# Layer 1 rotary buffers deepened, with the faded-state buffer moved onto the normalised-input tensor

A Trainium2 kernel in raw Bass, reviewed for correctness before it was run.

## The reference

~~~python
import numpy as np
import jax
import jax.numpy as jnp
def _softmax(x, axis=-1):
    return jax.nn.softmax(x, axis=axis)
def _gelu(x):
    return jax.nn.gelu(x, approximate=True)
def _silu(x):
    return jax.nn.silu(x)
def _sigmoid(x):
    return jax.nn.sigmoid(x)
def _layernorm(x, axis=-1, eps=1e-05):
    m = jnp.mean(x, axis=axis, keepdims=True)
    v = jnp.var(x, axis=axis, keepdims=True)
    return (x - m) / jnp.sqrt(v + eps)
def _scatter_add(tgt, idx, src, axis=0):
    return tgt.at[idx].add(src)
def _segment_sum(src, seg, n):
    return jax.ops.segment_sum(src, seg, n)
kernel_name = 'mk_prb_d2_jaxref_r8_b3cfeb'
def setup_inputs(seed: int=0):
    np.random.seed(seed)
    _w = jnp.asarray
    def _L0_attn_setup():
        import jax, jax.numpy as jnp
        import numpy as np
        N_HEADS = 16
        def _alibi_causal_mask(T, n_heads, dtype):
            slopes = (1.0 / jnp.power(2.0, jnp.arange(1, n_heads + 1, dtype=dtype)))[:, None, None]
            idx = jnp.arange(T)
            rel = (idx[None, :] - idx[:, None]).astype(dtype)
            alibi = jnp.tril(rel)
            causal = jnp.where(idx[None, :] > idx[:, None], -jnp.inf, 0.0).astype(dtype)
            return (alibi + causal)[None, :, :] * slopes
        key = jax.random.key(seed)
        ks = jax.random.split(key, 5)
        B, T, C = (2, 256, 128)
        scale = 0.02
        return {'x': jax.random.normal(ks[0], (B, T, C), dtype=jnp.float32), 'W_attn': jax.random.normal(ks[1], (C, 3 * C), dtype=jnp.float32) * scale, 'b_attn': jax.random.normal(ks[2], (3 * C,), dtype=jnp.float32) * scale, 'W_proj': jax.random.normal(ks[3], (C, C), dtype=jnp.float32) * scale, 'b_proj': jax.random.normal(ks[4], (C,), dtype=jnp.float32) * scale}
    _L0_attn_in = _L0_attn_setup()
    def _L0_ffn_setup():
        import jax, jax.numpy as jnp
        import numpy as np
        LN_EPS = 0.001
        EPS = 1e-05
        QB = 128.0
        def ste_round(x):
            return x + jax.lax.stop_gradient(jnp.round(x) - x)
        key = jax.random.key(seed)
        k1, k2 = jax.random.split(key)
        x = jax.random.normal(k1, (4, 1024, 128), dtype=jnp.float32)
        weight = jax.random.normal(k2, (128, 128), dtype=jnp.float32) * 0.02
        ln_gamma = jnp.ones((128,), dtype=jnp.float32)
        ln_beta = jnp.zeros((128,), dtype=jnp.float32)
        return {'x': x, 'weight': weight, 'ln_gamma': ln_gamma, 'ln_beta': ln_beta}
    _L0_ffn_in = _L0_ffn_setup()
    def _L1_attn_setup():
        import jax, jax.numpy as jnp
        import numpy as np
        B, S, DIM = (2, 1024, 128)
        NH, NKV, HD = (16, 4, 64)
        GROUPS = NH // NKV
        CHUNK = 128
        THETA = 10000.0
        def _slopes(h):
            return jnp.asarray([2.0 ** (-8.0 / h * (i + 1)) for i in range(h)], dtype=jnp.float32)
        def _rope_tables(s, d):
            inv = 1.0 / THETA ** (np.arange(0, d, 2, dtype=np.float64) / d)
            freqs = np.outer(np.arange(s, dtype=np.float64), inv)
            emb = np.concatenate([freqs, freqs], axis=-1)
            return (jnp.asarray(np.cos(emb), jnp.float32), jnp.asarray(np.sin(emb), jnp.float32))
        def _apply_rope(x, cos, sin):
            x1, x2 = jnp.split(x, 2, axis=-1)
            rot = jnp.concatenate([-x2, x1], axis=-1)
            return x * cos + rot * sin
        def _lightning_attn(q, k, v, slopes, chunk):
            b, h, s, d = q.shape
            nc = s // chunk
            t = jnp.arange(chunk, dtype=jnp.float32)
            sl = slopes[:, None, None]
            mask = jnp.where(t[:, None] >= t[None, :], jnp.exp(-sl * (t[:, None] - t[None, :])), 0.0)
            q_dec = jnp.exp(-slopes[:, None] * (t + 1.0))[..., None]
            k_dec = jnp.exp(-slopes[:, None] * (chunk - 1.0 - t))[..., None]
            blk_dec = jnp.exp(-slopes * chunk)[None, :, None, None]
            def to_chunks(x):
                return x.reshape(b, h, nc, chunk, d).transpose(2, 0, 1, 3, 4)
            qc, kc, vc = (to_chunks(q), to_chunks(k), to_chunks(v))
            def step(kv, inp):
                qi, ki, vi = inp
                scores = jnp.einsum('bhtd,bhsd->bhts', qi, ki) * mask
                o = jnp.einsum('bhts,bhsd->bhtd', scores, vi) + jnp.einsum('bhtd,bhde->bhte', qi * q_dec, kv)
                kv = blk_dec * kv + jnp.einsum('bhtd,bhte->bhde', ki * k_dec, vi)
                return (kv, o)
            kv0 = jnp.zeros((b, h, d, d), q.dtype)
            _, outs = jax.lax.scan(step, kv0, (qc, kc, vc))
            return outs.transpose(1, 2, 0, 3, 4).reshape(b, h, s, d)
        key = jax.random.key(seed)
        k0, k1, k2, k3, k4 = jax.random.split(key, 5)
        x = jax.random.normal(k0, (B, S, DIM), jnp.float32)
        Wq = jax.random.normal(k1, (NH * HD, DIM), jnp.float32) * 0.02
        Wk = jax.random.normal(k2, (NKV * HD, DIM), jnp.float32) * 0.02
        Wv = jax.random.normal(k3, (NKV * HD, DIM), jnp.float32) * 0.02
        Wo = jax.random.normal(k4, (DIM, NH * HD), jnp.float32) * 0.02
        return {'x': x, 'Wq': Wq, 'Wk': Wk, 'Wv': Wv, 'Wo': Wo}
    _L1_attn_in = _L1_attn_setup()
    def _L1_ffn_setup():
        import jax, jax.numpy as jnp
        import numpy as np
        B, S, D, O, E, R = (8, 256, 128, 128, 8, 4)
        TOP_K = 2
        SCALING = 4.0 / 4.0
        key = jax.random.key(seed)
        k0, k1, k2, k3, k4 = jax.random.split(key, 5)
        hidden_states = jax.random.normal(k0, (B, S, D), dtype=jnp.float32)
        W_lin = jax.random.normal(k1, (O, D), dtype=jnp.float32) * 0.02
        b_lin = jnp.zeros((O,), dtype=jnp.float32)
        gate_w = jax.random.normal(k2, (E, D), dtype=jnp.float32) * 0.02
        left = jax.random.normal(k3, (E, D, R), dtype=jnp.float32) * 0.02
        right = jax.random.normal(k4, (E, R, O), dtype=jnp.float32) * 0.02
        return {'hidden_states': hidden_states, 'W_lin': W_lin, 'b_lin': b_lin, 'gate_w': gate_w, 'left': left, 'right': right}
    _L1_ffn_in = _L1_ffn_setup()
    _d = {'L0_attn_x': _L0_attn_in['x'], 'L0_attn_W_attn': _L0_attn_in['W_attn'], 'L0_attn_b_attn': _L0_attn_in['b_attn'], 'L0_attn_W_proj': _L0_attn_in['W_proj'], 'L0_attn_b_proj': _L0_attn_in['b_proj'], 'L0_ffn_weight': _L0_ffn_in['weight'], 'L0_ffn_ln_gamma': _L0_ffn_in['ln_gamma'], 'L0_ffn_ln_beta': _L0_ffn_in['ln_beta'], 'L1_attn_Wq': _L1_attn_in['Wq'], 'L1_attn_Wk': _L1_attn_in['Wk'], 'L1_attn_Wv': _L1_attn_in['Wv'], 'L1_attn_Wo': _L1_attn_in['Wo'], 'L1_ffn_W_lin': _L1_ffn_in['W_lin'], 'L1_ffn_b_lin': _L1_ffn_in['b_lin'], 'L1_ffn_gate_w': _L1_ffn_in['gate_w'], 'L1_ffn_left': _L1_ffn_in['left'], 'L1_ffn_right': _L1_ffn_in['right']}
    _x0 = _d['L0_attn_x']
    _d['L0_attn_x'] = jax.random.normal(jax.random.fold_in(jax.random.key(seed), 1), (2, 1024, 128), dtype=_x0.dtype)
    del _x0
    return _d
def reference(L0_attn_x, L0_attn_W_attn, L0_attn_b_attn, L0_attn_W_proj, L0_attn_b_proj, L0_ffn_weight, L0_ffn_ln_gamma, L0_ffn_ln_beta, L1_attn_Wq, L1_attn_Wk, L1_attn_Wv, L1_attn_Wo, L1_ffn_W_lin, L1_ffn_b_lin, L1_ffn_gate_w, L1_ffn_left, L1_ffn_right):
    def _L0_attn_ref(x, W_attn, b_attn, W_proj, b_proj):
        import jax, jax.numpy as jnp
        import numpy as np
        N_HEADS = 16
        def _alibi_causal_mask(T, n_heads, dtype):
            slopes = (1.0 / jnp.power(2.0, jnp.arange(1, n_heads + 1, dtype=dtype)))[:, None, None]
            idx = jnp.arange(T)
            rel = (idx[None, :] - idx[:, None]).astype(dtype)
            alibi = jnp.tril(rel)
            causal = jnp.where(idx[None, :] > idx[:, None], -jnp.inf, 0.0).astype(dtype)
            return (alibi + causal)[None, :, :] * slopes
        B, T, C = x.shape
        H = N_HEADS
        D = C // H
        qkv = x @ W_attn + b_attn
        q, k, v = jnp.split(qkv, 3, axis=-1)
        q = q.reshape(B, T, H, D).transpose(0, 2, 1, 3)
        k = k.reshape(B, T, H, D).transpose(0, 2, 1, 3)
        v = v.reshape(B, T, H, D).transpose(0, 2, 1, 3)
        att = jnp.einsum('bhtd,bhsd->bhts', q, k) / jnp.sqrt(jnp.asarray(D, x.dtype))
        att = att + _alibi_causal_mask(T, H, x.dtype)[None]
        att = jax.nn.softmax(att, axis=-1)
        y = jnp.einsum('bhts,bhsd->bhtd', att, v)
        y = y.transpose(0, 2, 1, 3).reshape(B, T, C)
        return y @ W_proj + b_proj
    def _L0_ffn_ref(x, weight, ln_gamma, ln_beta):
        import jax, jax.numpy as jnp
        import numpy as np
        LN_EPS = 0.001
        EPS = 1e-05
        QB = 128.0
        def ste_round(x):
            return x + jax.lax.stop_gradient(jnp.round(x) - x)
        mu = jnp.mean(x, axis=-1, keepdims=True)
        var = jnp.var(x, axis=-1, keepdims=True)
        xn = (x - mu) * jax.lax.rsqrt(var + LN_EPS) * ln_gamma + ln_beta
        beta = jnp.mean(jnp.abs(weight))
        w_q = jnp.clip(ste_round(weight / (beta + EPS)), -1.0, 1.0)
        gamma = jnp.max(jnp.abs(xn))
        xq = jnp.clip(xn * QB / gamma, -QB + EPS, QB - EPS)
        y = jnp.einsum('bsd,du->bsu', xq, w_q)
        return y * (gamma * beta / QB)
    def _L1_attn_ref(x, Wq, Wk, Wv, Wo):
        import jax, jax.numpy as jnp
        import numpy as np
        B, S, DIM = (2, 1024, 128)
        NH, NKV, HD = (16, 4, 64)
        GROUPS = NH // NKV
        CHUNK = 128
        THETA = 10000.0
        def _slopes(h):
            return jnp.asarray([2.0 ** (-8.0 / h * (i + 1)) for i in range(h)], dtype=jnp.float32)
        def _rope_tables(s, d):
            inv = 1.0 / THETA ** (np.arange(0, d, 2, dtype=np.float64) / d)
            freqs = np.outer(np.arange(s, dtype=np.float64), inv)
            emb = np.concatenate([freqs, freqs], axis=-1)
            return (jnp.asarray(np.cos(emb), jnp.float32), jnp.asarray(np.sin(emb), jnp.float32))
        def _apply_rope(x, cos, sin):
            x1, x2 = jnp.split(x, 2, axis=-1)
            rot = jnp.concatenate([-x2, x1], axis=-1)
            return x * cos + rot * sin
        def _lightning_attn(q, k, v, slopes, chunk):
            b, h, s, d = q.shape
            nc = s // chunk
            t = jnp.arange(chunk, dtype=jnp.float32)
            sl = slopes[:, None, None]
            mask = jnp.where(t[:, None] >= t[None, :], jnp.exp(-sl * (t[:, None] - t[None, :])), 0.0)
            q_dec = jnp.exp(-slopes[:, None] * (t + 1.0))[..., None]
            k_dec = jnp.exp(-slopes[:, None] * (chunk - 1.0 - t))[..., None]
            blk_dec = jnp.exp(-slopes * chunk)[None, :, None, None]
            def to_chunks(x):
                return x.reshape(b, h, nc, chunk, d).transpose(2, 0, 1, 3, 4)
            qc, kc, vc = (to_chunks(q), to_chunks(k), to_chunks(v))
            def step(kv, inp):
                qi, ki, vi = inp
                scores = jnp.einsum('bhtd,bhsd->bhts', qi, ki) * mask
                o = jnp.einsum('bhts,bhsd->bhtd', scores, vi) + jnp.einsum('bhtd,bhde->bhte', qi * q_dec, kv)
                kv = blk_dec * kv + jnp.einsum('bhtd,bhte->bhde', ki * k_dec, vi)
                return (kv, o)
            kv0 = jnp.zeros((b, h, d, d), q.dtype)
            _, outs = jax.lax.scan(step, kv0, (qc, kc, vc))
            return outs.transpose(1, 2, 0, 3, 4).reshape(b, h, s, d)
        b, s, _ = x.shape
        q = (x @ Wq.T).reshape(b, s, NH, HD).transpose(0, 2, 1, 3)
        k = (x @ Wk.T).reshape(b, s, NKV, HD).transpose(0, 2, 1, 3)
        v = (x @ Wv.T).reshape(b, s, NKV, HD).transpose(0, 2, 1, 3)
        cos, sin = _rope_tables(s, HD)
        q = _apply_rope(q, cos, sin)
        k = _apply_rope(k, cos, sin)
        k = jnp.repeat(k, GROUPS, axis=1)
        v = jnp.repeat(v, GROUPS, axis=1)
        out = _lightning_attn(q, k, v, _slopes(NH), CHUNK)
        out = out.transpose(0, 2, 1, 3).reshape(b, s, NH * HD)
        return out @ Wo.T
    def _L1_ffn_ref(hidden_states, W_lin, b_lin, gate_w, left, right):
        import jax, jax.numpy as jnp
        import numpy as np
        B, S, D, O, E, R = (8, 256, 128, 128, 8, 4)
        TOP_K = 2
        SCALING = 4.0 / 4.0
        bsz, seq, d_in = hidden_states.shape
        x = hidden_states.reshape(-1, d_in)
        logits = x @ gate_w.T
        scores = jax.nn.softmax(logits, axis=-1)
        weights, idx = jax.lax.top_k(scores, TOP_K)
        base = x @ W_lin.T + b_lin
        left_sel = left[idx]
        right_sel = right[idx]
        t = jnp.einsum('nd,nkdr->nkr', x, left_sel)
        out_k = jnp.einsum('nkr,nkro->nko', t, right_sel)
        lora = jnp.sum(weights[..., None] * out_k, axis=1) * SCALING
        return (base + lora).reshape(bsz, seq, -1)
    x = L0_attn_x
    xn = _layernorm(x, axis=-1)
    x = x + _L0_attn_ref(xn, L0_attn_W_attn, L0_attn_b_attn, L0_attn_W_proj, L0_attn_b_proj) + _L0_ffn_ref(xn, L0_ffn_weight, L0_ffn_ln_gamma, L0_ffn_ln_beta)
    xn = _layernorm(x, axis=-1)
    x = x + _L1_attn_ref(xn, L1_attn_Wq, L1_attn_Wk, L1_attn_Wv, L1_attn_Wo) + _L1_ffn_ref(xn, L1_ffn_W_lin, L1_ffn_b_lin, L1_ffn_gate_w, L1_ffn_left, L1_ffn_right)
    return x
_drawn_inputs = setup_inputs
def setup_inputs(seed=0):
    import zlib
    import numpy as np
    out = dict(_drawn_inputs(seed))
    spreads = {'L0_ffn_ln_gamma': (1.0, 0.2), 'L0_ffn_ln_beta': (0.0, 0.474), 'L1_ffn_b_lin': (0.0, 0.1)}
    factors = {'L0_attn_W_attn': 5.699,
     'L0_attn_b_attn': 8.0,
     'L0_attn_W_proj': 5.06,
     'L0_attn_b_proj': 2.756,
     'L1_ffn_gate_w': 8.0,
     'L1_ffn_left': 8.0,
     'L1_ffn_right': 8.0}
    for name, (base, spread) in spreads.items():
        noise = np.random.default_rng([zlib.crc32(name.encode()), seed]).standard_normal(out[name].shape)
        drawn = base * np.exp(spread * noise) if base else spread * noise
        out[name] = jnp.asarray(drawn.astype(out[name].dtype))
    for name, factor in factors.items():
        out[name] = (out[name] * factor).astype(out[name].dtype)
    return out
~~~

## The kernel before

This version passed the check below.

Parts that the change does not touch are left out, as marked.

~~~python
from contextlib import ExitStack
import concourse.bass as bass
from concourse import mybir
F32 = mybir.dt.float32
BF16 = mybir.dt.bfloat16
F32R = mybir.dt.float32r
ALU = mybir.AluOpType
ACT = mybir.ActivationFunctionType
AX = mybir.AxisListType
RED = bass.bass_isa.ReduceOp
P = 128
B, T, C = 2, 1024, 128
NT = B * T // P
TPB = T // P
SPAN = 512
NSPAN = B * T // SPAN
TPS = SPAN // P
H0, D0 = 16, 8
GH = 4
NG = H0 // GH
GROUPS = [(b, g) for b in range(B) for g in range(NG)]
ALIBI_ROWS = 4
QK_ROWS = 9 * D0
MAX_K = 96
EXP_K = MAX_K + 3
VW = 16
STRIP = 32
H1, KV1, D1 = 16, 4, 64
HPG = H1 // KV1
QT = H1 * D1 // P
NCH = B * T // P
PROJ = 2 + QT
PROJ_OF = [range(0, 3), range(3, 7), range(7, PROJ), range(0)]
SIN_SLOTS, TURN_SLOTS = 2, 3
E1, R1, TOPK = 8, 4, 2
GL = E1 + E1 * R1
WCOLS = {}
_at = 0
for _name, _n in [("ident", P), ("attn", 3 * C), ("bq", 1), ("bk", 1), ("bv", C), ("lng", 1), ("lnb", 1),
                  ("bproj", 1), ("ffn0", C), ("proj", C), ("q1", H1 * D1),
                  ("k1", KV1 * D1), ("v1", KV1 * D1), ("wo1", QT * C), ("lin1", C),
                  ("gl1", GL), ("blin", 1)]:
    WCOLS[_name] = (_at, _at + _n)
    _at += _n
NW = _at
FRONT = WCOLS["q1"][0]
CCOLS = {}
_at = 0
for _name, _n in [("cos", T), ("sin", T), ("decay", H1 * P), ("qdec", QT * P), ("kdec", H1),
                  ("blkdec", 2 * QT)]:
    CCOLS[_name] = (_at, _at + _n)
    _at += _n
NC_ = _at
UNITS = [(0, [(0, 0, 512)]), (0, [(1, 1, 384), (3, 3, 128)]), (0, [(2, 2, 256)]),
         (1, [(0, 4, 512)]), (1, [(1, 4, 512)]), (1, [(2, 4, 512)]), (1, [(3, 4, 512)]),
         (1, [(4, 4, 512)]), (1, [(5, 5, 384), (7, 7, 128)]), (1, [(6, 6, 256)])]
NU = len(UNITS)
NSTEP = NU * len(GROUPS)
UNIT_W = [sum(n for _, _, n in segs) for _, segs in UNITS]
MAXU = [[(h, a, 0)] + ([(h, b_, a + 1)] if b_ is not None else [])
        for h in range(GH) for a, b_ in ((7, None), (6, 0), (5, 1), (4, 2))]
MAXU += [[(h, 3, 0), (h + 1, 3, 4)] for h in (0, 2)]
NMAX = len(MAXU)
EARLY = 5
P_SLOTS = 3
ST_BANKS = 3
OP_SLOTS = 3
FIRST_ITEMS = 24
ITEM_RATE = 2.5
LEAD = 16
TAIL_STEP = NSTEP - LEAD + 2
def item_stream():
    out = []
    for n in range(len(GROUPS)):
        for u in range(NMAX):
            out.append(("max", n, u))
            if u == 1 and n:
                out.append(("turn", n - 1, 0))
    out += [("xn2T", b, 0) for b in range(B)] + [("turn", len(GROUPS) - 1, 0)]
    return out, out + [("yt", 0, 0), ("yt", 0, 1), ("yt", 1, 0), ("yT", 0, 0), ("yt", 1, 1), ("proj", 0, 0),
                       ("yT", 1, 0), ("back", 0, 0), ("proj", 1, 0), ("back", 1, 0), ("xn1T", 0, 0)]
MAIN_ITEMS, ITEMS = item_stream()
TURN_AT = {n: k for k, (kind, n, _) in enumerate(ITEMS) if kind == "turn"}
ITEM_AT = {(kind, n): k for k, (kind, n, u) in enumerate(ITEMS) if u == 0}
TRI = []
for _s in range(NSTEP):
    TRI.append((TRI[-1] if TRI else 0) + sum(i0 == j for j, i0, _ in UNITS[_s % NU][1]))
TAIL = len(ITEMS) - len(MAIN_ITEMS)
LN1_STEP = TAIL_STEP + TAIL
def items_of_step(s):
    def upto(s):
        return min(len(MAIN_ITEMS), FIRST_ITEMS + int(ITEM_RATE * s), (s + LEAD) * len(MAIN_ITEMS) // NSTEP) \
            + (TAIL if s == NSTEP - 1 else min(TAIL - 1, max(0, s - TAIL_STEP)))
    return range(upto(s - 1) if s else 0, upto(s))
def step_of(k):
    return next(s for s in range(NSTEP) if k in items_of_step(s))
X2_STEP = NU
FFN_STEP = step_of(len(MAIN_ITEMS) - 1) + 1
def build(nc, x, w, wright, consts, alibi_q, alibi_k, masks, out):
    alibi_q, alibi_k, masks = (v.bitcast(BF16) for v in (alibi_q, alibi_k, masks))
    with ExitStack() as ctx:
        def sb(name, shape, dt=F32, c=ctx):
            return c.enter_context(nc.sbuf_tensor(name, shape, dt))
        def sem(name):
            return ctx.enter_context(nc.semaphore(name))
        PS = ctx.enter_context(nc.psum_tensor("PS", [P, 8, 512], F32))
        x_sb = sb("x_sb", [P, NT, C])
        w_sb = sb("w_sb", [P, NW])
        c_sb = sb("c_sb", [P, NC_])
        right_sb = sb("right_sb", [E1 * R1, C])
        W = {n: w_sb[:, a:b] for n, (a, b) in WCOLS.items()}
        K = {n: c_sb[:, a:b] for n, (a, b) in CCOLS.items()}
        xn = sb("xn", [P, NT, C])
        xnT = sb("xnT", [P, B * T])
        stats = sb("stats", [P, NT, 6])
        mv = sb("mv", [P, NT, 2])
        std = sb("std", [P, NT])
        rstd = sb("rstd", [P, NT])
        rstd2 = sb("rstd2", [P, NT])
        l0 = ExitStack()
        xn2T = sb("xn2T", [P, B * T], c=l0)
        split = ExitStack()
        part_a = sb("part_a", [P, NSPAN, 3, SPAN], BF16, split)
        rest = sb("rest", [P, NSPAN, SPAN], F32, split)
        part_b = sb("part_b", [P, 2, 3, T], BF16, split)
        split.close()
        yacc = sb("yacc", [P, len(GROUPS), T], F32, l0)
        mrow = sb("mrow", [P, 2, T], BF16, l0)
        sT = sb("sT", [P, 2, SPAN], F32, l0)
        y = xnT[:, T:2 * T].rearrange("p (a n c) -> p a n c", n=TPS, c=C)
        yT = xn[:, TPB:NT, :].rearrange("p (a n) c -> p a (n c)", a=2)
        wq_a, wq_b, wq_c = xn[:, 0, :], xn[:, 1, :], W["ffn0"]
        vaug = sb("vaug", [P, NT, H0, VW], F32, l0)
        q_op = sb("q_op", [P, OP_SLOTS, GH, T], BF16, l0)
        k_op = sb("k_op", [P, OP_SLOTS, GH, T], BF16, l0)
        prob = sb("prob", [P, P_SLOTS, GH, SPAN], F32, l0)
        pmax = sb("pmax", [P, NMAX, TPB], F32, l0)
        rmax = sb("rmax", [P, GH, TPB], F32, l0)
        rleft = sb("rleft", [P, 2, GH, TPB], F32, l0)
        mpart = sb("mpart", [P, TPB, GH, 3], BF16, l0)
        rden = sb("rden", [P, 2, TPS * GH], F32, l0)
        masks_sb = sb("masks_sb", [P, 2, P], BF16, l0)
        ident_b, causal_b = masks_sb[:, 0, :], masks_sb[:, 1, :]
        small = sb("small", [P, 8], F32, l0)
        l0.close()
        l1 = ExitStack()
        twT = xn[0:E1 * R1, TPB:NT, :].rearrange("p (s n) c -> p s (n c)", s=2)
        oT = sb("oT", [P, 2, QT, SPAN], F32, l1)
        faded = sb("faded", [P, QT, P], F32, l1)
        fT = sb("fT", [P, SPAN], F32, l1)
        vdec = sb("vdec", [P, 2, KV1, HPG, D1], F32, l1)
        vk = sb("vk", [P, 2, 2 * KV1 * D1], F32, l1)
        by_sin = sb("by_sin", [P, SIN_SLOTS, SPAN], F32, l1)
        turned = sb("turned", [P, TURN_SLOTS, SPAN], F32, l1)
        qr = sb("qr", [P, 2, QT, SPAN], F32, l1)
        kr = sb("kr", [P, 2, 2, SPAN], F32, l1)
        q_hi = sb("q_hi", [P, 2, QT, P], F32R, l1)
        q_lo = sb("q_lo", [P, 2, QT, P], F32R, l1)
        k_hi = sb("k_hi", [P, 2, 2, 2, P], F32R, l1)
        k_lo = sb("k_lo", [P, 2, 2, 2, P], F32R, l1)
        qd = sb("qd", [P, 2, QT, P], F32, l1)
        sm = sb("sm", [P, 4, SPAN], F32, l1)
        state = sb("state", [P, 2, QT, P], F32, l1)
        l1.close()
        spare, taken = oT[:, 1, :, :].rearrange("p k t -> p (k t)"), [0]
        def of_spare(n, c):
            taken[0] += n * c
            return spare[:, taken[0] - n * c:taken[0]].rearrange("p (n c) -> p n c", n=n)
        gl_sb, ex = of_spare(NT, GL), of_spare(NT, E1)
        sc = of_spare(NT, 2 * E1)
        kept, top, col = of_spare(NT, 2 * E1), of_spare(NT, 8), of_spare(3, NT)
        tw = w_sb[:, WCOLS["attn"][0]:WCOLS["attn"][0] + NT * E1 * R1].rearrange("p (n c) -> p n c", n=NT)
        q_scr = nc.dram_tensor("q_scr", [B, H0, 3 * D0, T], BF16, kind="Internal").ap()
        k_scr = nc.dram_tensor("k_scr", [B, H0, 5 * D0, T], BF16, kind="Internal").ap()
        s_front = sem("s_front")
        s_masks = sem("s_masks")
        s_big = sem("s_big")
        s_x = [sem(f"s_x{i}") for i in range(NSPAN)]
        dve = sem("dve")
        s_clear = sem("s_clear")
        s_var = sem("s_var")
        s_std = sem("s_std")
        s_xn = sem("s_xn")
        fillA, freeA = sem("fillA"), sem("freeA")
        fillD, freeD = sem("fillD"), sem("freeD")
        s_bq = sem("s_bq")
        s_part = [sem(f"s_part{i}") for i in range(3)]
        s_left = sem("s_left")
        s_unit, s_unit_used = sem("s_unit"), sem("s_unit_used")
        s_scr = [sem(f"s_scr{i}") for i in range(B)]
        s_rstd2 = sem("s_rstd2")
        s_xn2 = sem("s_xn2")
        s_kconst = sem("s_kconst")
        s_op = [sem(f"s_op{i}") for i in range(OP_SLOTS)]
        s_vaug = sem("s_vaug")
        s_gmax = sem("s_gmax")
        s_gall = sem("s_gall")
        s_ffn = sem("s_ffn")
        s_clip = sem("s_clip")
        s_item, s_item_used = sem("s_item"), sem("s_item_used")
        s_mpart = sem("s_mpart")
        s_mop = [sem(f"s_mop{i}") for i in range(2)]
        s_st = sem("s_st")
        s_exp = sem("s_exp")
        s_tri = sem("s_tri")
        s_pv = sem("s_pv")
        s_acc = sem("s_acc")
        s_out = sem("s_out")
        s_glx = sem("s_glx"); s_ex = sem("s_ex"); s_tw = sem("s_tw")
        s_zero = sem("s_zero")
        s_pj, s_pj_free = sem("s_pj"), sem("s_pj_free")
        s_turned = [sem(f"s_turned{i}") for i in range(TURN_SLOTS)]
        s_qr = sem("s_qr"); s_kr = sem("s_kr"); s_hi, s_lo = sem("s_hi"), sem("s_lo")
        s_z, s_zf = sem("s_z"), sem("s_zf")
        s_vd = sem("s_vd"); s_qd = sem("s_qd")
        s_sc, s_sm = sem("s_sc"), sem("s_sm")
        s_kv = sem("s_kv")
        s_state, s_faded = sem("s_state"), sem("s_faded")
        s_o, s_oT = sem("s_o"), sem("s_oT")
        RA, RD = [], []
        FIRST = range(NSPAN // B)
        RA += [("xnT", i) for i in FIRST] + [(name, i) for i in FIRST for name in "qk"]
        RD += [("v", i) for i in FIRST]
        SECOND = range(NSPAN // B, NSPAN)
        UB = [("xnT", i) for i in SECOND] + [(name, i) for i in SECOND for name in "qk"] + [("v", i) for i in SECOND]
        UB_AT = {n: k for k, n in enumerate(UB)}
        def parts_of(k):
            if k < NSPAN:
                return part_a[:, k, :, :]
            t = SPAN * ((k - NSPAN) // 2)
            return part_b[:, k % 2, :, t:t + SPAN]
        A1 = len(RA)
        D1_ = len(RD)
        RD += [("yt", i, g) for i in SECOND for g in range(NG)] + [("back", i) for i in SECOND]
        for i in SECOND:
            RA += [("yT", i), ("proj", i)]
        POST = []
        for i, ms in zip(SECOND, (range(0, 3), range(0))):
            POST += [("yt", i, g) for g in range(NG)] + [("p", 0, m) for m in ms]
        i, j = SECOND
        POST += [("yT", i), ("p", 0, 3), ("p", 0, 4), ("proj", i), ("yT", j), ("p", 0, 5), ("back", i), ("p", 0, 6),
                 ("proj", j), ("p", 0, 7), ("back", j), ("p", 0, 8), ("p", 0, 9)]
        PJ = [("p", 0, m) for m in range(PROJ)]
        GATE_CHUNK = 1
        Z = [("vk", 0)]
        for c in range(NCH):
            i, ch = divmod(c, TPS)
            if i + 1 < NSPAN:
                PJ += [("p", i + 1, m) for m in PROJ_OF[ch]]
            if ch == 0 and i:
                Z.append(("out", i - 1))
            if ch == 1 and i:
                PJ.append(("back", i - 1))
            if c == GATE_CHUNK:
                PJ += [("gl", j) for j in range(NSPAN)]
                Z += [("xn1T", j) for j in SECOND]
            if ch == TPS - 1:
                Z.append(("twT", i))
            if c + 1 < NCH:
                Z.append(("vk", c + 1))
        Z.append(("out", NSPAN - 1))
        PJ.append(("back", NSPAN - 1))
        PJ_at = {n: k for k, n in enumerate(PJ)}
        Z_at = {n: k for k, n in enumerate(Z)}
        def sums(c):
            return c - c // TPB
        def later(c):
            return c - (c + TPB - 1) // TPB
        def fades(c):
            return c - (c + TPB - 1) // TPB - c // TPB
        def states(c):
            return 2 * sums(c)
        def bank_a(k):
            return (k % 4, 4) if k < A1 else (2 + k % 2, 2)
        def wait_rotated(engine, n):
            i, m = divmod(n, PROJ)
            engine.wait_ge(s_kr, 2 * i + min(m, 2))
            if QT * i + max(m - 2, 0):
                engine.wait_ge(s_qr, QT * i + max(m - 2, 0))
        A_at = {n: i for i, n in enumerate(RA)}
        D_at = {n: i for i, n in enumerate(RD)}
        block = ctx.enter_context(nc.Block())
        OP_EACH = 16 * (1 + 2 * GH)
        SCR_EACH = 16 * 8 * NSPAN // B
        @block.sync
        def _(sp):
            xt = x.rearrange("(n p) c -> p n c", p=P)
            for i in range(NSPAN):
                sp.dma_start(x_sb[:, TPS * i:TPS * i + TPS, :], xt[:, TPS * i:TPS * i + TPS, :]).then_inc(s_x[i], 16)
                if i == 0:
                    sp.dma_start(w_sb[:, 0:FRONT], w[:, 0:FRONT]).then_inc(s_front, 16)
            sp.dma_start(masks_sb[:, :, :], masks).then_inc(s_masks, 16)
            def store(b, n, a, src, cs):
                for at in ((a,) if n == 0 or a == 2 else (a, a + 3)):
                    dst = (q_scr, k_scr)[n][b, :, D0 * at:D0 * at + D0, cs]
                    sp.dma_start(dst, src).then_inc(s_scr[b], 16)
            def load_ops(n):
                b, g = GROUPS[n]
                slot = n % OP_SLOTS
                if n >= OP_SLOTS:
                    sp.wait_ge(s_st, GH * NU * (n - OP_SLOTS + 1))
                if n % NG == 0:
                    sp.wait_ge(s_scr[b], SCR_EACH)
                sp.dma_start(q_op[0:ALIBI_ROWS, slot, :, :],
                             alibi_q[g * GH:g * GH + GH].rearrange("h r t -> r h t")).then_inc(s_op[slot], 16)
                for h in range(GH):
                    hh = g * GH + h
                    sp.dma_start(q_op[ALIBI_ROWS:ALIBI_ROWS + QK_ROWS, slot, h, :],
                                 q_scr[b, hh].rearrange("(o r) t -> o r t", o=1).broadcast_to([3, 3 * D0, T])).then_inc(s_op[slot], 16)
                    parts = k_scr[b, hh]
                    windows = bass.AP(tensor=parts.tensor, offset=parts.offset, ap=[[D0 * T, 3], [T, 3 * D0], [1, T]])
                    sp.dma_start(k_op[ALIBI_ROWS:ALIBI_ROWS + QK_ROWS, slot, h, :], windows).then_inc(s_op[slot], 16)
            def load_m(n):
                slot = n % OP_SLOTS
                sp.wait_ge(s_item_used, TURN_AT[n] + 1)
                for h in range(GH):
                    sp.dma_start(q_op[MAX_K:MAX_K + 3, slot, h, :],
                                 mrow[MAX_K + 3 * h:MAX_K + 3 * h + 3, n % 2, :]).then_inc(s_mop[n % 2], 16)
            def store_parts(ks):
                for k in ks:
                    i, n = divmod(k, 2)
                    b, half = divmod(i, 2)
                    for a in range(3):
                        sp.wait_ge(s_part[a], k + 1)
                        store(b, n, a, parts_of(k)[:, a, :], slice(SPAN * half, SPAN * half + SPAN))
            store_parts(range(NSPAN))
            sp.wait_ge(s_clear, 2)
            for r0, r1, k0 in ((0, ALIBI_ROWS, 0), (MAX_K, EXP_K, ALIBI_ROWS)):
                rows = alibi_k[k0:k0 + r1 - r0].rearrange("r (o t) -> r o t", o=1)
                sp.dma_start(k_op[r0:r1, :, :, :].rearrange("r s h t -> r (s h) t"),
                             rows.broadcast_to([r1 - r0, OP_SLOTS * GH, T])).then_inc(s_kconst, 16)
            for n in range(OP_SLOTS):
                load_ops(n)
            store_parts(range(NSPAN, 2 * NSPAN))
            load_m(0)
            sp.dma_start(w_sb[:, FRONT:], w[:, FRONT:]).then_inc(s_big, 16)
            sp.dma_start(c_sb[:, :], consts).then_inc(s_big, 16)
            sp.dma_start(right_sb[:, :], wright).then_inc(s_big, 16)
            load_m(1)
            for n in range(2, len(GROUPS)):
                if n + 1 < len(GROUPS):
                    load_ops(n + 1)
                load_m(n)
            ot = out.rearrange("(n p) c -> p n c", p=P)
            def turn_halves(i, ms):
                if i == NSPAN:
                    return
                for m in ms:
                    n = PROJ * i + m
                    sp.wait_ge(s_pj_free, PJ_at[("p", i, m)] + 1)
                    if n >= TURN_SLOTS:
                        wait_rotated(sp, n - TURN_SLOTS + 1)
                    for odd in range(2):
                        sp.dma_start(turned[odd:P:2, n % TURN_SLOTS, :], by_sin[1 - odd:P:2, n % SIN_SLOTS, :]).then_inc(s_turned[n % TURN_SLOTS], 16)
            def store_out(i):
                sp.wait_ge(s_pj_free, PJ_at[("back", i)] + 1)
# ... lines 357 to 366 left out
        def _(pe):
# ... lines 368 to 380 left out
            for i in FIRST:
                ps = unit_a(("xnT", i))
                pe.wait_ge(s_xn, TPS * (i + 1))
                for j in range(TPS):
                    last = tr(ps[:, P * j:P * j + P], xn[:, TPS * i + j, :], W["ident"])
                last.then_inc(fillA, 1)
            for i in FIRST:
# ... lines 388 to 400 left out
            def item(k):
# ... lines 402 to 423 left out
                elif kind != "turn":
# ... lines 425 to 445 left out
                    else:
# ... lines 447 to 450 left out
                        for j in range(TPB):
                            last = tr(o[:, j // TPS, P * (j % TPS):P * (j % TPS) + P], xn[:, TPB * n + j, :], W["ident"])
                    last.then_inc(s_item, 1)
                else:
# ... lines 455 to 491 left out
            def unit_b(k):
# ... lines 493 to 498 left out
                if name == "xnT":
                    pe.wait_ge(s_xn, TPS * (i + 1))
                    for j in range(TPS):
                        last = tr(ps[:, P * j:P * j + P], xn[:, TPS * i + j, :], W["ident"])
                else:
                    pe.wait_ge(s_unit_used, UB_AT["xnT", i] + 1)
# ... lines 505 to 626 left out
            def span_out(i):
# ... lines 628 to 632 left out
                pe.wait_ge(s_oT, 2 * TPS * (i + 1))
                for kt in range(QT):
                    last = mm(ps, W["wo1"][:, C * kt:C * kt + C], oT[:, i % 2, kt, :], start=False, stop=(kt == QT - 1))
                last.then_inc(s_z, 1)
            def span_back(i):
# ... lines 638 to 642 left out
            def turn_late(i):
                ps = bank7(("xn1T", i))
                pe.wait_ge(s_xn, NT + TPS * (i + 1))
                for j in range(TPS):
                    last = tr(ps[:, P * j:P * j + P], xn[:, TPS * i + j, :], W["ident"])
                last.then_inc(s_z, 1)
            def gate(i):
# ... lines 650 to 706 left out
        def _(v):
# ... lines 708 to 730 left out
            def normalise(b, turn):
# ... lines 732 to 734 left out
                for i in range(TPB * b, TPB * b + TPB):
                    vec.tensor_scalar(xn[:, i, :], x_sb[:, i, :], mv[:, i, 0:1], rstd[:, i:i + 1],
                                      ALU.subtract, ALU.mult).then_inc(s_xn, 1)
            def wait_d(name):
# ... lines 739 to 919 left out
            def rope(i, ms):
                if i == NSPAN:
                    return
                for m in ms:
# ... lines 924 to 933 left out
                    note(vec.tensor_tensor(dst, PS[:, k % 2, :], K["cos"][:, t], ALU.mult))
                    if n >= SIN_SLOTS:
                        q, slot = divmod(n - SIN_SLOTS, TURN_SLOTS)
                        v.wait_ge(s_turned[slot], 32 * (q + 1))
                    vec.tensor_tensor(by_sin[:, n % SIN_SLOTS, :], PS[:, k % 2, :], K["sin"][:, t],
                                      ALU.mult).then_inc(s_pj_free, 1)
            def masked(c, g):
# ... lines 941 to 959 left out
            def advance(c):
# ... lines 961 to 966 left out
                for q in range(2):
# ... lines 968 to 972 left out
                    else:
                        vec.tensor_tensor(dst, new, faded[rows, :, rows], ALU.add).then_inc(s_state, 1)
            def span_back(i):
                k = PJ_at[("back", i)]
# ... lines 977 to 1008 left out
        def _(a):
# ... lines 1010 to 1074 left out
            def high_parts(c):
# ... lines 1076 to 1079 left out
                if ch == 0:
                    a.wait_ge(s_kr, 2 * (i + 1))
                    a.wait_ge(s_qr, QT * (i + 1))
                if c >= 2:
                    a.wait_ge(s_sc, KV1 * (c - 1))
# ... lines 1085 to 1142 left out
        def _(g_):
# ... lines 1144 to 1156 left out
            def normalise_again(j):
                if j == 0:
                    g_.wait_ge(s_rstd2, 1)
                    g_.wait_ge(s_unit, UB_AT["xnT", SECOND[-1]] + 1)
                po.tensor_scalar(xn[:, j, :], xn[:, j, :], rstd2[:, j:j + 1], None, ALU.mult).then_inc(s_xn2, 1)
            def whole_sums():
                g_.wait_ge(s_gmax, 1)
# ... lines 1164 to 1182 left out
            def rotate(i, ms):
                if i == NSPAN:
                    return
                for m in ms:
                    n = PROJ * i + m
                    g_.wait_ge(s_turned[n % TURN_SLOTS], 32 * (n // TURN_SLOTS + 1))
                    dst, done = (kr[:, i % 2, m, :], s_kr) if m < 2 else (qr[:, i % 2, m - 2, :], s_qr)
                    po.tensor_tensor(dst, dst, turned[:, n % TURN_SLOTS, :], ALU.add).then_inc(done, 1)
            def fade_q(c):
                if c % TPB == 0:
                    return
                i, ch = divmod(c, TPS)
                g_.wait_ge(s_qr, QT * (i + 1))
                if c >= 2:
                    g_.wait_ge(s_o, 2 * (c - 1))
                po.tensor_tensor(qd[:, c % 2, :, :], qr[:, i % 2, :, P * ch:P * ch + P],
                                 K["qdec"].rearrange("p (k t) -> p k t", k=QT), ALU.mult).then_inc(s_qd, 1)
            def fade_v(c):
                if c % TPB == TPB - 1:
# ... lines 1202 to 1210 left out
            def fade_state(c):
                if c % TPB in (0, TPB - 1):
                    return
                g_.wait_ge(s_state, states(c))
                fade = K["blkdec"].rearrange("p (m o) -> p m o", o=1).broadcast_to([P, 2 * QT, D1])
                po.tensor_tensor(faded[:, :, :].rearrange("p k (q e) -> p (k q) e", q=2),
                                 state[:, c % 2, :, :].rearrange("p k (q e) -> p (k q) e", q=2), fade, ALU.mult).then_inc(s_faded, 1)
            rotate(0, range(PROJ))
# ... lines 1219 to 1230 left out
def _tile_heads():
    import numpy as np
    return np.arange(H1).reshape(KV1 // 2, 2, HPG).transpose(0, 2, 1).reshape(QT, 2)
def _layer_1_constants():
    import numpy as np
    inv = 1.0 / 10000.0 ** (np.arange(0, D1, 2, dtype=np.float64) / D1)
    angle = np.outer(inv, np.arange(T, dtype=np.float64))
    cos = np.tile(np.repeat(np.cos(angle), 2, axis=0), (2, 1))
    sin = np.sin(angle)
    sin = np.tile(np.stack([sin, -sin], axis=1).reshape(D1, T), (2, 1))
# ... lines 1241 to 1244 left out
    tiles = _tile_heads()
    qdec = np.concatenate([np.repeat(np.exp(-slope[tiles[k]][:, None] * (t + 1.0)), D1, axis=0) for k in range(QT)], axis=1)
    kdec = np.exp(-slope[None, :] * (P - 1.0 - t)[:, None])
    blkdec = np.broadcast_to(np.exp(-slope * P)[tiles].reshape(1, -1), (P, 2 * QT))
    parts = {"cos": cos, "sin": sin, "decay": decay, "qdec": qdec, "kdec": kdec, "blkdec": blkdec, }
    return np.concatenate([parts[n].astype(np.float32) for n in CCOLS], axis=1)
# ... lines 1251 to 1261 left out
def kernel(**inputs):
# ... lines 1263 to 1272 left out
    parts = {
        "ident": np.eye(P, dtype=np.float32), "attn": a["L0_attn_W_attn"], "proj": a["L0_attn_W_proj"], "ffn0": a["L0_ffn_weight"],
        "q1": by_tile(paired(wq, H1)).T, "k1": paired(wk, KV1).T, "v1": wv.T,
        "wo1": by_tile(wo.T).reshape(QT, P, C).transpose(1, 0, 2).reshape(P, QT * C),
        "lin1": a["L1_ffn_W_lin"].T,
        "gl1": np.concatenate([a["L1_ffn_gate_w"].T, a["L1_ffn_left"].transpose(1, 0, 2).reshape(C, E1 * R1)], axis=1),
# ... lines 1279 to 1290 left out
    args = [nc.dram_tensor(n, v.shape, mybir.dt.from_np(v.dtype), kind="ExternalInput").ap() for n, v in arrays.items()]
    args.append(nc.dram_tensor("out_dram", (B * T, C), F32, kind="ExternalOutput").ap())
# ... lines 1293 to 1296 left out
~~~

## The change

The change gives the layer 1 rotary pipeline more room. `by_sin` goes from two slots to three and `turned` from three to four, so the projections, the partition-swapping DMAs and the GpSimd adds can run further apart. SBUF is almost full, so the 4 KiB per partition this costs comes from `faded`. That buffer becomes a view of the first eight tiles of `xn`, which are idle once batch 0 has been transposed for layer 1.

~~~diff
--- before.py
+++ after.py
@@ -30,9 +30,9 @@
 QT = H1 * D1 // P
 NCH = B * T // P
 PROJ = 2 + QT
 PROJ_OF = [range(0, 3), range(3, 7), range(7, PROJ), range(0)]
-SIN_SLOTS, TURN_SLOTS = 2, 3
+SIN_SLOTS, TURN_SLOTS = 3, 4
 E1, R1, TOPK = 8, 4, 2
 GL = E1 + E1 * R1
 WCOLS = {}
 _at = 0
@@ -143,11 +143,11 @@
         ident_b, causal_b = masks_sb[:, 0, :], masks_sb[:, 1, :]
         small = sb("small", [P, 8], F32, l0)
         l0.close()
         l1 = ExitStack()
+        faded = xn[:, 0:QT, :]
         twT = xn[0:E1 * R1, TPB:NT, :].rearrange("p (s n) c -> p s (n c)", s=2)
         oT = sb("oT", [P, 2, QT, SPAN], F32, l1)
-        faded = sb("faded", [P, QT, P], F32, l1)
         fT = sb("fT", [P, SPAN], F32, l1)
         vdec = sb("vdec", [P, 2, KV1, HPG, D1], F32, l1)
         vk = sb("vk", [P, 2, 2 * KV1 * D1], F32, l1)
         by_sin = sb("by_sin", [P, SIN_SLOTS, SPAN], F32, l1)
~~~

## The check

The check is the build for the chip, then a run in the instruction-level simulator with its race detector on. The run must end, and the outputs must be finite and agree with the reference within bounds. The ways it can end:

A. it passes
B. a data race: two accesses to the same memory (SBUF, PSUM or DRAM) that nothing orders, a PSUM bank conflict among them
C. a semaphore race: a wait that different increments can meet, or an increment or clear that is not ordered with a wait and can change what the wait sees
D. deadlock or hang: instructions wait on each other for ever, whether the build finds the cycle, the simulator stops, or the run times out
E. NaN or inf turns up in an output or on the way
F. wrong values: finite, but they differ from the reference by more than the check allows
G. a read of memory that was never written or still holds another tile's data, or an access out of bounds
H. the build refuses the kernel: no space, an operand or instruction that the hardware rules do not allow, or a check of the builder such as low-precision accumulation
I. the chip stops the program with an error

## The review, before the run

**Space.** Dropping `faded` frees 8·128·4 = 4096 B per partition. One more slot in each of `by_sin` and `turned` costs 2·2048 B. The `l1` total stays at 151552 B, so the build should still fit.

**`faded` on `xn[:, 0:QT, :]`.** The shape is unchanged at [128, 8, 128], and the view slices and rearranges as before.
- The last layer 1 reader of these tiles is the PE transpose item `("xn1T", 0, 0)`. The other `xn` views in layer 1, `twT` and the late `xn1T` spans, use tiles 8 to 15.
- The first write is `fade_state(1)`, which waits `s_state >= 2`. That value depends on chunk 0's kv product, then on its projections, then on the transposes. The order holds.
- Reuse between chunks keeps the old `s_state`/`s_faded` handshake.

**Slot counts.**
- `rope` waits on the swap of projection n-3 through `divmod(n - SIN_SLOTS, TURN_SLOTS)` before it rewrites a `by_sin` slot.
- `turn_halves` waits `wait_rotated(sp, n - TURN_SLOTS + 1)`.
- `rotate` waits `32 * (n // TURN_SLOTS + 1)`. Two DMAs of 16 per use give 32.
- A slot's next DMA pair is issued only after its previous use was added, so no partial count can satisfy a wait. Deeper rings add no cycle.

**Overlay of `l1` on `l0`.** Both stacks start at the same address, and the change moves tensors inside `l1`. Offsets in bytes per partition:
- `l0`: `xn2T` 0, `yacc` 8192, `mrow` 40960, `sT` 45056 (slot 1 at 47104), `vaug` 49152, `q_op` 65536.
- `l1` before: `oT` 0, `faded` 32768, `fT` 36864, `vdec` 38912, `vk` 47104, `by_sin` 51200, `turned` 55296, `qr` 61440.
- `l1` after: `fT` 32768, `vdec` 34816, `vk` 43008, `by_sin` 47104, `turned` 53248, `qr` 61440.

`turned` now covers `vaug` tiles 4 to 11. All PV matmuls precede the first layer 1 projection on PE, so that is safe. `fT`, `vdec` and `vk` land on `yacc`, `mrow` and `sT` slot 0, but they are first written after the `POST` list, so they also look safe.

`by_sin` slot 0 is different. It now occupies 47104..49152, exactly `sT[:, 1, :]`. Before, `by_sin` began inside `vaug`, which was dead by then.

`POST` interleaves span 0's projections with the layer 0 tail of batch 1: `("back", i), ("p", 0, 6), ("proj", j), ("p", 0, 7), ("back", j)`, with j = 3. The proj and back bodies are not shown. `RA` puts `("proj", i)` on ScalarE and `RD` puts `("back", i)` on VectorE. `sT`, with two span-wide slots, is the natural staging between them, so span 3 would use slot 1.

With three slots, projections 0, 3, 6 and 9 use `by_sin` slot 0:
- For n = 6, VectorE writes the slot in `rope`. Two sync-queue DMAs then read it after `s_pj_free`.
- At about the same time ScalarE evacuates proj 3 into the same bytes, gated by PE's fill semaphore. PE need not wait for `rope` of n = 6, because proj uses banks 2 and 3 while the projections use banks 0 and 1.
- Nothing shown makes ScalarE wait for `s_turned` or for that `rope`. PE's back 3 then reads bytes that VectorE may have overwritten.

The `rope` wait on `s_turned` orders `by_sin` only against itself. It does not protect `sT`. Projection 0 is safe from back 1 of batch 0, which is finished by then. Projection 9 is safe, since it follows back 3.

**Least trust:** `by_sin` slot 0 over `sT` slot 1 during `POST`. The race detector should report it before any value comparison.

**Numerics and dtypes:** no arithmetic changes.

A 9%, B 80%, C 1%, D 1%, E 1%, F 5%, G 1%, H 2%, I 0%.

Forecast: B

## The result

The version failed with a data race.

~~~text
RaceCondition: Single-core race (core 0)
WRITE(sT) without proper synchronization with prior op READ(by_sin) that updates s_turned3 to 16, but this WRITE only waited on s_turned3 >= 0. The prior op is SDMA packets on HWDGE queue of SP (qSPDynamicHW) engines 0,1,2,3,4,5,6,7,8,9,10,11,12,13,14,15 (#153 on engine 0).
Prior Instruction I-249 :  SP DMACopy wait:S[s_pj_free]>=4 out=[dt.float32@turned_set+1536:[[4096, 64], [1, 512]]] in=[dt.float32@by_sin_set+1536:[[3072, 64], [1, 512]]] queue=qSPDynamicHW mode=Copy oob_is_err=True cce_op=AluOpType.bypass single_packet=False ant_dge_precooked=False  update:S[s_turned3]+=16
Current Instruction I-6013 : ACT Activation wait:S[fillA]>=10 out=[dt.float32@sT_set+512:[[1024, 128], [1, 512]]] in=[dt.float32@PS_set+1536:[[4096, 128], [1, 512]], dt.float32@w_sb_set+644:[[3630, 128], [1, 1]], 1, 0] func=ActivationFunctionType.Identity  update:S[freeA]++1
~~~

## The repair

A later version passed the same check. Against the failing version:

~~~diff
--- before.py
+++ after.py
@@ -144,28 +144,28 @@
         small = sb("small", [P, 8], F32, l0)
         l0.close()
         l1 = ExitStack()
         faded = xn[:, 0:QT, :]
         twT = xn[0:E1 * R1, TPB:NT, :].rearrange("p (s n) c -> p s (n c)", s=2)
         oT = sb("oT", [P, 2, QT, SPAN], F32, l1)
         fT = sb("fT", [P, SPAN], F32, l1)
         vdec = sb("vdec", [P, 2, KV1, HPG, D1], F32, l1)
         vk = sb("vk", [P, 2, 2 * KV1 * D1], F32, l1)
+        sm = sb("sm", [P, 4, SPAN], F32, l1)
         by_sin = sb("by_sin", [P, SIN_SLOTS, SPAN], F32, l1)
         turned = sb("turned", [P, TURN_SLOTS, SPAN], F32, l1)
         qr = sb("qr", [P, 2, QT, SPAN], F32, l1)
         kr = sb("kr", [P, 2, 2, SPAN], F32, l1)
         q_hi = sb("q_hi", [P, 2, QT, P], F32R, l1)
         q_lo = sb("q_lo", [P, 2, QT, P], F32R, l1)
         k_hi = sb("k_hi", [P, 2, 2, 2, P], F32R, l1)
         k_lo = sb("k_lo", [P, 2, 2, 2, P], F32R, l1)
         qd = sb("qd", [P, 2, QT, P], F32, l1)
-        sm = sb("sm", [P, 4, SPAN], F32, l1)
         state = sb("state", [P, 2, QT, P], F32, l1)
         l1.close()
         spare, taken = oT[:, 1, :, :].rearrange("p k t -> p (k t)"), [0]
         def of_spare(n, c):
             taken[0] += n * c
             return spare[:, taken[0] - n * c:taken[0]].rearrange("p (n c) -> p n c", n=n)
         gl_sb, ex = of_spare(NT, GL), of_spare(NT, E1)
         sc = of_spare(NT, 2 * E1)
         kept, top, col = of_spare(NT, 2 * E1), of_spare(NT, 8), of_spare(3, NT)
~~~

## Which parts matter

Each of these was run through the same check:

- only the part of the repair at lines 153 to 153 (from `by_sin = sb("by_sin", [P, SIN_SLOTS, SPAN], F32, l1)`) of the failing version: was refused by the build ("ValueError: Tensor name 'sm' already used (TensorDebugInfo(tensor_name='sm', format='NHC', shape=VecI64([128, 4, 512]))) /   line 1294, in kernel: build(nc, *args) /   line 163, in build: sm = sb("sm", [P, 4, SPAN], F32, l1)")

## Why

**The fault.** Taking `faded` out of `l1` moves `fT`, `vdec`, `vk` and the start of `by_sin` down by 4096 B per partition; the two extra slots then leave `qr` and what follows it where they were. `by_sin` used to start at byte 51200 of the overlay, inside `vaug`. It now starts at 32768 (`oT`) + 2048 (`fT`) + 8192 (`vdec`) + 4096 (`vk`) = 47104.

In `l0`, `sT` starts at 8192 + 32768 + 4096 = 45056 and has two slots of 2048 B. Its slot 1 covers 47104 to 49152, exactly the bytes of `by_sin` slot 0. `sT` is still in use when `by_sin` is first filled, because `POST` mixes layer 1 projections of span 0 with the end of layer 0.

**Reading the message.**
- The read `by_sin_set+1536` with step 3072 is partition 1, every second partition, slot 0, since a row holds 3·512 = 1536 elements.
- The destination `turned_set+1536` is partition 0, slot 3, since a row holds 2048.
- Slot 0 of three and slot 3 of four, at the first use of `s_turned3`, give n = 3. `s_pj_free>=4` agrees with `PJ_at[("p", 0, 3)] + 1`. This is the first swap DMA of projection 3.
- The write waits `fillA>=10`. `RA` holds six units for batch 0, then yT 2, proj 2, yT 3 and proj 3, so the tenth fill is proj 3. The rest fits: bank 3, the bias at column 644 (`bproj`), and `sT_set+512`, which is slot 1.

**Why nothing orders them.** The printed ScalarE write waits only for PE's fill. GpSimd's `rotate` awaits the swap of projection 3, but nothing shown carries that wait to PE or ScalarE before proj 3. VectorE first awaits that swap in `rope` for n = 6: `divmod(6 - 3, 4)` gives slot 3 and a wait for 32. That `rope` raises `s_pj_free` to 7.

With the banks alternating as `PS[:, k % 2, :]`, PE first needs that value before `("p", 0, 8)`. In `POST`, `("proj", j)` comes earlier. The PE bodies are left out, so this bank wait is inferred, but the tool confirms that ScalarE waited only on `s_turned3 >= 0`.

The same argument explains why swap 0 is not reported: `rope` 3 awaits it, and `("p", 0, 5)` needs `rope` 3 before proj 3. `rope` 6 also writes the shared slot with no order against proj 3 in the code shown. The message names only the swap pair.

**The repair.** It declares `sm` (8192 B) before `by_sin` instead of after `qd`. `sm` then takes 47104 to 55296, `by_sin` 55296 to 61440 and `turned` 61440 to 69632. `by_sin` and `turned` now lie over `vaug` and the start of `q_op`, whose layer 0 work is over.

`sm` inherits `sT` slot 1. `high_parts` waits `s_qr` for all of span 0, so scores made from those parts need projection 9, which follows back 3 in `POST`. This assumes `sm` holds the masked scores; its writer is left out. The overlap of `by_sin` with `sT` is gone, so this is a cure and does not merely silence the check.

Both lines of the repair are one move. The run of the added line alone was refused for the duplicate name `sm`, so it says nothing about the race. The slot counts and `faded` on `xn` stay in the passing version. By the arithmetic, the old slot counts would leave `by_sin` at 47104 too; that was not run.

## On a chip

Yes. `by_sin` slot 0 and `sT` slot 1 are the same SBUF bytes, and the Trainium skill's architecture page says that engines run in parallel and that unsynchronised access to the same memory is a real hazard. Depending on timing, the swap of projection 3 could read layer 0 values, and by the code shown `rope` 6 could overwrite proj 3's output; no chip run is shown.

## The review in hindsight

The forecast was right in both letter and place. The deciding step was writing out the byte offsets of both overlays, which showed that `by_sin` slot 0 "now occupies 47104..49152, exactly `sT[:, 1, :]`", and then setting that beside the order in `POST`.

One real flaw is the pair it worked out. It listed "projections 0, 3, 6 and 9", examined 6, cleared 0 and 9, and said nothing of 3. The tool reported the swap DMA of projection 3 against proj 3.

The code shown leads to that pair. The wait in `rope` for n = 6 is VectorE's first to cover swap 3, and PE first needs its `s_pj_free` increment for projection 8, which `POST` places after proj 3. The hazard described for n = 6 follows from the same overlap but was not what the run reported.

## What to carry to other kernels

When tensors share space through a stack of scopes, removing or resizing one can move whatever is declared after it. Recompute the byte ranges of both scopes, and for each new overlap ask which waits order the old tensor's last use before the new tensor's first write. Where two phases are interleaved, place the buffers filled early over memory that is already dead, and check every slot of a ring, since an earlier use may be ordered where a later one is not. Waits that protect a ring against its own reuse are not made to order another tensor at the same address, so trace that order separately.
